# A change to a kernel

A Trainium2 kernel in raw Bass. Each change is traced through the code before it is run; then its result is given, and at the end why.

## The inputs

From the reference program:

~~~python
kernel_name = 'mk_rec_standalone_d1_rec_r8_7a23cd'
~~~

The reference program's inputs, by name, type and shape:

~~~text
r_dense_inputs: float32 [2048, 13]
r_sparse_inputs: int32 [2048, 26]
L0_rec_emb_tables: float32 [26, 12500, 64]
L0_rec_bot_W0: float32 [13, 512]
L0_rec_bot_b0: float32 [512]
L0_rec_bot_g0: float32 [512]
L0_rec_bot_beta0: float32 [512]
L0_rec_bot_W1: float32 [512, 256]
L0_rec_bot_b1: float32 [256]
L0_rec_bot_g1: float32 [256]
L0_rec_bot_beta1: float32 [256]
L0_rec_bot_W2: float32 [256, 64]
L0_rec_bot_b2: float32 [64]
L0_rec_bot_g2: float32 [64]
L0_rec_bot_beta2: float32 [64]
L0_rec_top_W0: float32 [415, 512]
L0_rec_top_b0: float32 [512]
L0_rec_top_g0: float32 [512]
L0_rec_top_beta0: float32 [512]
L0_rec_top_W1: float32 [512, 256]
L0_rec_top_b1: float32 [256]
L0_rec_top_g1: float32 [256]
L0_rec_top_beta1: float32 [256]
L0_rec_top_W2: float32 [256, 1]
L0_rec_top_b2: float32 [1]
L0_rec_top_g2: float32 [1]
L0_rec_top_beta2: float32 [1]
~~~

## The kernel

This version passes the check below. Parts that the changes do not touch are left out, as marked.

~~~python
from contextlib import ExitStack
import concourse.bass as bass
from concourse import mybir
F32 = mybir.dt.float32
F32R = mybir.dt.float32r
I32 = mybir.dt.int32
U32 = mybir.dt.uint32
ALU = mybir.AluOpType
ACT = mybir.ActivationFunctionType
P = 128
B = 2048
NF = 26
V = NF + 1
D = 64
VOCAB = 12500
DENSE = 13
H0, H1 = 512, 256
K0, K1 = H0 // P, H1 // P
EPS = 1e-5
QUAD = 32
NQ = P // QUAD
ZC = 7
UNIT = P // 2
PARTS = B // (2 * UNIT)
SLOTS = 3
LOOPS = (PARTS - 1) // SLOTS
LAST = PARTS - 1
LAST_SLOT = LAST % SLOTS
LAST_GROUPS = ((0, 8), (8, 12), (12, 13))
HALF = H0 // 2
TP = NF // 2
GROUP = 4
GROUPS = -(-TP // GROUP)
RX = UNIT // NQ
ZM = NF
CHUNK = 512
CHUNKS = B // CHUNK
CU = CHUNK // UNIT
PW = NF
FIRST_COLS = slice(0, SLOTS * PW)
LATER_COLS = slice(SLOTS * PW, PARTS * PW)
PARAMS = {}
# ... lines 43 to 47 left out
NPARAM = sum(w for _, w in PARAMS.values())
def group_pairs(g):
    return range(g * GROUP, min((g + 1) * GROUP, TP))
def quadrant_columns(q):
    return min(ZC, NF - ZC * q)
def rec_program(nc, idx, table, dense_t, params, identity, bw0, bw1, bw2, tw0x, twx, tw1, out):
    ctx = ExitStack()
    with ctx:
        def sb(name, shape, dt=F32):
            return ctx.enter_context(nc.sbuf_tensor(name, shape, dt))
        def ps(name, shape):
            return ctx.enter_context(nc.psum_tensor(name, shape, F32))
        def sem(name):
            return ctx.enter_context(nc.semaphore(name))
# ... lines 62 to 67 left out
        emb = sb("emb", [P, SLOTS, TP, 2, D])
        emb_last = emb[:, LAST_SLOT, :, :, :].rearrange("p k h d -> p (k h d)").rearrange(
            "p (h k d) -> p h k d", h=2, k=TP)
        TT = sb("TT", [P, 2, UNIT, V])
        Zs = sb("Zs", [P, ZC, 2 * UNIT])
        pre0 = sb("pre0", [P, 2, HALF])
        x_all = sb("x_all", [P, B])
        h0_block = sb("h0_block", [P, 2, CHUNK])
        h0_part = h0_block[:, 0, :].rearrange("p (k b) -> p k b", k=K0)
        hidden0 = {"hi": sb("hidden0_hi", [P, K0, B], F32R), "lo": sb("hidden0_lo", [P, K0, B], F32R)}
# ... lines 78 to 80 left out
        ident = sb("ident", [P, P])
        bw0_sb = sb("bw0_sb", [DENSE, H0])
        w1_sb = {"bot": sb("bw1_sb", [P, K0, H1]), "top": sb("tw1_sb", [P, K0, H1])}
        w1_scaled = {"hi": sb("w1_hi", [P, K0, H1], F32R), "lo": sb("w1_lo", [P, K0, H1], F32R)}
        bw2_sb = sb("bw2_sb", [P, K1, 2 * D])
        w2_scaled = sb("w2_scaled", [P, K1, 2 * D])
        tw0_sb = sb("tw0_sb", [P, ZC, H0])
        twx_sb = sb("twx_sb", [P, H0])
        stats = {("bot", 0): sb("stats_b0", [P, K0, CHUNKS, 6]), ("bot", 1): sb("stats_b1", [P, K1, CHUNKS, 6]),
                 ("bot", 2): sb("stats_b2", [P, 1, CHUNKS, 6]), ("top", 0): sb("stats_t0", [P, K0, PARTS, 6]),
                 ("top", 1): sb("stats_t1", [P, K1, CHUNKS, 6])}
# ... lines 92 to 103 left out
        logits = sb("logits", [P, CHUNK])
        logit_sum = sb("logit_sum", [P, 1])
        neg_mean = sb("neg_mean", [P, 1])
        logit_sq = sb("logit_sq", [P, CHUNK])
        sq_sum = sb("sq_sum", [P, 1])
        prob = sb("prob", [P, UNIT, CU])
        tr_bank = [ps("tr_bank%d" % k, [P, GROUP * P]) for k in range(2)]
        z_bank = [ps("z_bank%d" % k, [P, 512]) for k in range(2)]
        l0_bank = [ps("l0_bank%d" % k, [P, 512]) for k in range(K0)]
        last_tr_bank = [tr_bank[0], tr_bank[1], z_bank[1]]
        out_bank = [bank[:, :] for bank in l0_bank]
        small = tr_bank[1]
# ... lines 116 to 123 left out
        cleared = sem("cleared")
# ... lines 125 to 127 left out
        landed = [[sem("landed%d_%d" % (s, g)) for g in range(GROUPS)] for s in range(SLOTS)]
        landed_last = [[sem("landed_last%d_%d" % (h, g)) for g in range(len(LAST_GROUPS))] for h in range(2)]
        transposed = sem("transposed")
        tt_written = sem("tt_written")
        tt_x_written = sem("tt_x_written")
        z_started = sem("z_started")
        z_done = sem("z_done")
        z_taken_v = sem("z_taken_v")
        z_taken_a = sem("z_taken_a")
        l0_done = sem("l0_done")
        l0_relu = sem("l0_relu")
        top0_stats = sem("top0_stats")
        h0_hi = sem("h0_hi")
        h0_f32 = sem("h0_f32")
        h0_lo = {net: sem("h0_lo_" + net) for net in ("bot", "top")}
# ... lines 143 to 177 left out
        stored = sem("stored")
        def p_col(net, what, layer):
            at, width = PARAMS[net, what, layer]
            return par[:, at:at + width]
        def layer_width(net, layer):
            return PARAMS[net, "b", layer][1]
        def take_z(copy, bank, h, quadrants, x0=0, x1=RX):
            for j in quadrants:
                src = bank[QUAD * j:QUAD * j + V, x0 * ZM:x1 * ZM].rearrange("p (x c) -> p x c", c=ZM)
                for q in range(NQ):
                    w = quadrant_columns(q)
                    dst = Zs[QUAD * q:QUAD * q + V, 0:w, :].rearrange(
                        "p c (h x j) -> p h x j c", h=2, j=NQ)[:, h, x0:x1, j, :]
                    last = copy(dst, src[:, :, ZC * q:ZC * q + w])
            return last
        def last_blocks(g):
            k0, k1 = LAST_GROUPS[g]
            return [(k, min(k + 2, k1)) for k in range(k0, k1, 2)]
        def last_tt(copy, h, g, f):
            nb, n0 = len(last_blocks(g)), 2 * LAST_GROUPS[g][0]
            src = last_tr_bank[g][f * D:(f + 1) * D, 0:nb * P].rearrange("p (j e b) -> p j e b", j=nb, e=2)
            if g == len(LAST_GROUPS) - 1:
                return copy(TT[0:D, h, :, n0:n0 + 2].rearrange("p b e -> p e b"), src[:, 0, :, :])
            dst = TT[0:D, h, :, n0:n0 + 4 * nb].rearrange("p b (j n) -> p j n b", n=4)
            return copy(dst[:, :, 2 * f:2 * f + 2, :], src)
        def upper_copies(n):
            return n - n // len(LAST_GROUPS)
        def last_columns(h):
            return slice(LAST * 2 * UNIT + h * UNIT, LAST * 2 * UNIT + (h + 1) * UNIT)
        def act_copy(dst, src):
            return nc.scalar.activation(dst, src, ACT.Copy)
        block = ctx.enter_context(nc.Block())
        @block.sync
        def _(sp):
            sp.dma_start(idx_raw[:, FIRST_COLS], idx[:, FIRST_COLS]).then_inc(first_idx_loaded, 16)
            sp.dma_start(idx_raw[:, LATER_COLS], idx[:, LATER_COLS]).then_inc(idx_loaded, 16)
            sp.dma_start(dense_sb[:, :], dense_t).then_inc(bottom_loaded, 16)
            sp.dma_start(bw0_sb[:, :], bw0).then_inc(bottom_loaded, 16)
            sp.dma_start(par[:, :], params).then_inc(bottom_loaded, 16)
            sp.dma_start(w1_sb["bot"][:, :, :], bw1.rearrange("(k p) n -> p k n", p=P)).then_inc(bw1_loaded, 16)
            for dup in range(2):
                sp.dma_start(bw2_sb[:, :, dup * D:(dup + 1) * D],
                             bw2.rearrange("(k p) n -> p k n", p=P)).then_inc(bw1_loaded, 16)
            sp.dma_start(ident[:, :], identity).then_inc(ident_loaded, 16)
            sp.dma_start(tw0_sb[:, :, :], tw0x).then_inc(top_loaded, 16)
            sp.dma_start(twx_sb[:, :], twx).then_inc(top_loaded, 16)
            sp.dma_start(w1_sb["top"][:, :, :], tw1.rearrange("(k p) n -> p k n", p=P)).then_inc(top_loaded, 16)
            sp.wait_ge(prob_ready, 1)
            sp.dma_start(out, prob[0:P:QUAD, :, :].rearrange("p a b -> p (a b)")).then_inc(stored, 16)
            sp.wait_ge(stored, 16)
        @block.gpsimd
        def _(pool):
            for e in range(2):
                pool.iota(table_base[e * UNIT:(e + 1) * UNIT, :], pattern=[[2 * VOCAB, TP], [0, 2]],
                          base=e * VOCAB, channel_multiplier=0).then_inc(base_ready, 1)
            with pool.Fori(0, LOOPS) as it:
                for s in range(SLOTS):
                    pool.wait_ge(slot_open, it * SLOTS + (s + 1))
                    pool.sem_inc(part_started, 1)
                    for k in range(TP):
                        for h in range(2):
                            col = 2 * k + h
                            pool.indirect_dma_start(
                                out=emb[:, s, k, h, :], out_offset=None, in_=table,
                                in_offset=bass.IndirectOffsetOnAxis(ap=stage[:, s, col:col + 1], axis=0),
                            ).then_inc(landed[s][k // GROUP], 16)
            pool.wait_ge(slot_open, PARTS)
            pool.sem_inc(part_started, 1)
            for h in range(2):
                for g, (k0, k1) in enumerate(LAST_GROUPS):
                    for k in range(k0, k1):
                        col = 2 * k + h
                        pool.indirect_dma_start(
                            out=emb_last[:, h, k, :], out_offset=None, in_=table,
                            in_offset=bass.IndirectOffsetOnAxis(ap=stage[:, LAST_SLOT, col:col + 1], axis=0),
                        ).then_inc(landed_last[h][g], 16)
            for n, o in enumerate((0, 2, 1, 3)):
                pool.wait_ge(last_hi, n + 1)
                part = slice(LAST * 2 * UNIT, B)
                pool.tensor_tensor(hidden0["lo"][:, o, part], h0_part[:, o, :], hidden0["hi"][:, o, part],
                                   ALU.subtract).then_inc(last_lo, 1)
        @block.tensor
        def _(pe):
            def keep_clock(n, bank):
                for _ in range(n):
                    nc.tensor.matmul(bank[:, :], idle_operand[:, 0:P], idle_operand[:, :], start=True, stop=True)
            def layer_out(net, layer, k):
                if k >= len(out_bank):
                    pe.wait_ge(relu_done[net, layer], k - len(out_bank) + 1)
                return out_bank[k % len(out_bank)]
            def fold_shift(net, weights, layer, width):
                pe.wait_ge(coef_ready[net, layer], 1)
                shift = norm[net, layer][:, 9, :]
                kn = layer_width(net, layer)
                for o in range(width):
                    for k in range(kn):
                        mm = nc.tensor.matmul(small[:, o:o + 1], weights[:, k, o * P:(o + 1) * P],
                                              shift[:, k:k + 1], start=(k == 0), stop=(k == kn - 1))
                mm.then_inc(fold_done[net, layer], 1)
# ... lines 277 to 294 left out
                                nc.tensor.matmul(bank, w1_scaled["hi"][:, k, o * P:(o + 1) * P],
                                                 hidden0[part][:, k, ch * CHUNK:(ch + 1) * CHUNK],
                                                 start=(n == 0 and part == "hi"), stop=False)
# ... lines 298 to 300 left out
                            mm = nc.tensor.matmul(bank, w1_scaled["lo"][:, k, o * P:(o + 1) * P],
                                                  hidden0["hi"][:, k, ch * CHUNK:(ch + 1) * CHUNK],
                                                  start=False, stop=(n == K0 - 1))
# ... lines 304 to 315 left out
            pe.wait_ge(scaled_v["bot", 1], 1)
            pe.wait_ge(relu_done["bot", 1], CHUNKS * K1)
            for ch in range(CHUNKS):
                bank = layer_out("bot", 2, ch)
                for k in range(K1):
                    mm = nc.tensor.matmul(bank, w2_scaled[:, k, :], hidden1[:, k, ch * CHUNK:(ch + 1) * CHUNK],
                                          start=(k == 0), stop=(k == K1 - 1))
                mm.then_inc(mm_done["bot", 2], 1)
            pe.wait_ge(bias_ready["bot", 1], 1)
            pe.wait_ge(ident_loaded, 16)
            pe.wait_ge(top_loaded, 48)
            pe.wait_ge(cleared, 1)
            with pe.Fori(0, LOOPS) as it:
                for s in range(SLOTS):
                    i = it * SLOTS + s
                    for g in range(GROUPS):
                        pairs = group_pairs(g)
                        pe.wait_ge(landed[s][g], (it + 1) * (len(pairs) * 2 * 16))
                        if g >= 2:
                            pe.wait_ge(tt_written, i * GROUPS + (g - 1))
                        for c, k in enumerate(pairs):
                            tr = nc.tensor.transpose(tr_bank[g % 2][:, c * P:(c + 1) * P],
                                                     emb[:, s, k, :, :].rearrange("p h d -> p (h d)"),
                                                     ident[:, :])
                        tr.then_inc(transposed, 1)
                    pe.wait_ge(tt_written, (i + 1) * GROUPS)
                    pe.wait_ge(tt_x_written, i + 1)
                    pe.sem_inc(z_started, 1)
                    for h in range(2):
                        bank = z_bank[h]
                        for x in range(RX):
                            for j in range(NQ):
                                one = TT[h * D:(h + 1) * D, 0, x * NQ + j, :]
                                mm = nc.tensor.matmul(bank[QUAD * j:QUAD * j + V, x * ZM:(x + 1) * ZM],
                                                      one, one[:, 1:V], start=True, stop=True)
                        mm.then_inc(z_done, 1)
                    keep_clock(7, tr_bank[0])
                    pe.wait_ge(z_taken_v, (i + 1) * 2)
                    pe.wait_ge(z_taken_a, (i + 1) * 2)
                    for o in range(K0):
                        acc = l0_bank[o][:, 0:2 * UNIT]
                        cols = slice(o * P, (o + 1) * P)
                        nc.tensor.matmul(acc, twx_sb[:, cols], x_all[:, bass.ds(i * (2 * UNIT), 2 * UNIT)],
                                         start=True, stop=False)
                        for c in range(ZC):
                            mm = nc.tensor.matmul(acc, tw0_sb[:, c, cols], Zs[:, c, :],
                                                  start=False, stop=(c == ZC - 1))
                        mm.then_inc(l0_done, 1)
            def last_transposes(h, g):
                pe.wait_ge(landed_last[h][g], (LAST_GROUPS[g][1] - LAST_GROUPS[g][0]) * 16)
                for c, (k, k_end) in enumerate(last_blocks(g)):
                    tr = nc.tensor.transpose(last_tr_bank[g][0:(k_end - k) * D, c * P:(c + 1) * P],
                                             emb_last[:, h, k:k_end, :].rearrange("p k d -> p (k d)"),
                                             ident[:, :])
                tr.then_inc(last_transposed, 1)
            def last_z(h):
                pe.wait_ge(last_tt_v, (h + 1) * len(LAST_GROUPS))
                pe.wait_ge(last_tt_a, upper_copies((h + 1) * len(LAST_GROUPS)))
                pe.wait_ge(tt_x_written, PARTS)
                for y in range(2):
                    for x in range(y * RX // 2, (y + 1) * RX // 2):
                        for j in range(NQ):
                            one = TT[0:D, h, x * NQ + j, :]
                            mm = nc.tensor.matmul(z_bank[y][QUAD * j:QUAD * j + V, x * ZM:(x + 1) * ZM],
                                                  one, one[:, 1:V], start=True, stop=True)
                    mm.then_inc(last_z_done, 1)
            def last_layer0(h, t, columns):
                for c in columns:
                    for f in range(2):
                        acc = l0_bank[t][f * UNIT:(f + 1) * UNIT, 0:P]
                        cols = slice(f * HALF + t * P, f * HALF + (t + 1) * P)
                        if c < 0:
                            mm = nc.tensor.matmul(acc, x_all[:, last_columns(h)], twx_sb[:, cols],
                                                  start=True, stop=False)
                        else:
                            mm = nc.tensor.matmul(acc, Zs[:, c, h * UNIT:(h + 1) * UNIT],
                                                  tw0_sb[:, c, cols], start=False, stop=(c == ZC - 1))
                return mm
            def last_back(h, t, copied, relu):
                pe.wait_ge(copied, h + 1)
                if h > 0:
                    pe.wait_ge(relu, h)
                nc.tensor.transpose(l0_bank[2 + t][:, 0:P], pre0[:, h, t * P:(t + 1) * P],
                                    ident[:, :]).then_inc(last_backs, 1)
            def last_layer0_with_back(h):
                pe.wait_ge(last_taken_v, (h + 1) * 2)
                pe.wait_ge(last_taken_a, (h + 1) * 2)
                last_layer0(h, 0, range(-1, ZC)).then_inc(last_l0, 1)
                last_layer0(h, 1, range(-1, 3))
                last_back(h, 0, pre0_a, last_relu_a)
                last_layer0(h, 1, range(3, ZC)).then_inc(last_l0, 1)
# ... lines 407 to 448 left out
        def _(act):
            def relu_blocks(net, layer, blocks, dest, bias):
                for n, (o, ch) in enumerate(blocks):
                    act.wait_ge(mm_done[net, layer], n + 1)
                    nc.scalar.activation(dest[:, o, ch * CHUNK:(ch + 1) * CHUNK], out_bank[n % len(out_bank)],
                                         ACT.Relu, bias=bias[:, o:o + 1]).then_inc(relu_done[net, layer], 1)
            def std(net, layer, var, ready, count):
                act.wait_ge(ready, count)
                nc.scalar.activation(norm[net, layer][:, 1, 0:layer_width(net, layer)], var, ACT.Sqrt,
                                     bias=eps_col[:, :]).then_inc(std_ready[net, layer], 1)
            def layer_std(net, layer):
                std(net, layer, moments[net, layer][:, 0:layer_width(net, layer), 1], bn_step[net, layer], 1)
            def layer1(net):
                layer_std(net, 0)
                act.wait_ge(scale_ready[net, 0], 1)
                for k in range(K0 // 2, K0):
                    nc.scalar.activation(w1_scaled["hi"][:, k, :], w1_sb[net][:, k, :], ACT.Copy,
                                         scale=norm[net, 0][:, 8, k:k + 1]).then_inc(scaled_a[net, 0], 1)
                act.wait_ge(bias_ready[net, 0], 1)
                relu_blocks(net, 1, [(o, ch) for ch in range(CHUNKS) for o in range(K1)], hidden1, bias1[net])
            act.wait_ge(bottom_loaded, 48)
            for n in range(CHUNKS * K0):
# ... lines 471 to 477 left out
                nc.scalar.activation(h0_block[:, n % 2, :], bank, ACT.Relu,
                                     bias=bias).then_inc(relu_done["bot", 0], 1)
            act.wait_ge(bw1_loaded, 48)
            layer1("bot")
            layer_std("bot", 1)
            act.wait_ge(bias_ready["bot", 1], 1)
            relu_blocks("bot", 2, [(0, ch) for ch in range(CHUNKS)], x_all[:, :].rearrange("p (a b) -> p a b", a=1),
                        bias2["bot"])
            layer_std("bot", 2)
            act.wait_ge(coef_ready["bot", 2], 1)
            nc.scalar.activation(x_all[:, :], x_all[:, :], ACT.Identity, scale=norm["bot", 2][:, 8, 0:1],
                                 bias=norm["bot", 2][:, 9, 0:1]).then_inc(x_ready, 1)
            act.wait_ge(x_ready, 1)
            act.wait_ge(cleared, 1)
            with act.Fori(0, LOOPS) as it:
                for s in range(SLOTS):
                    i = it * SLOTS + s
                    for h in range(2):
                        half = slice(h * D, (h + 1) * D)
                        last = nc.scalar.activation(TT[half, 0, :, NF:V].rearrange("p b v -> p (b v)"),
                                                    x_all[half, bass.ds(i * (2 * UNIT) + h * UNIT, UNIT)],
                                                    ACT.Copy)
                    last.then_inc(tt_x_written, 1)
                    for h in range(2):
                        act.wait_ge(z_done, i * 2 + (h + 1))
                        take_z(act_copy, z_bank[h], h, (2, 3)).then_inc(z_taken_a, 1)
                    for o in range(K0):
                        act.wait_ge(l0_done, i * K0 + (o + 1))
                        nc.scalar.activation(h0_part[:, o, :], l0_bank[o][:, 0:2 * UNIT], ACT.Relu,
                                             bias=p_col("top", "b", 0)[:, o:o + 1]).then_inc(h0_f32, 1)
                        nc.scalar.activation(hidden0["hi"][:, o, bass.ds(i * (2 * UNIT), 2 * UNIT)],
                                             l0_bank[o][:, 0:2 * UNIT], ACT.Relu,
                                             bias=p_col("top", "b", 0)[:, o:o + 1]).then_inc(l0_relu, 1)
            for h in range(2):
                last = nc.scalar.activation(TT[0:D, h, :, NF:V].rearrange("p b v -> p (b v)"),
                                            x_all[0:D, last_columns(h)], ACT.Copy)
            last.then_inc(tt_x_written, 1)
            def last_upper(h, g):
                act.wait_ge(last_transposed, h * len(LAST_GROUPS) + g + 1)
                last_tt(act_copy, h, g, 1).then_inc(last_tt_a, 1)
            for h in range(2):
                for g in range(h, len(LAST_GROUPS) - 1):
# ... lines 520 to 539 left out
            layer_std("top", 1)
            act.wait_ge(logits_done, 1)
            act.wait_ge(bias_ready["top", 1], 1)
            nc.scalar.activation(logits[:, :], out_bank[0], ACT.Relu, bias=bias2["top"][:, :],
                                 accum_out=logit_sum[:, :]).then_inc(logit_summed, 1)
            act.wait_ge(logit_summed, 1)
            act.wait_ge(mean_ready, 1)
            nc.scalar.activation(logit_sq[:, :], logits[:, :], ACT.Square, bias=neg_mean[:, :],
                                 accum_out=sq_sum[:, :]).then_inc(sq_summed, 1)
            std("top", 2, out_bank[2][:, 0:1], sqmean_done, 1)
            act.wait_ge(coef_ready["top", 2], 1)
            nc.scalar.activation(prob[:, :, :].rearrange("p b u -> p u b"),
                                 logits[:, :].rearrange("p (u b) -> p u b", u=CU), ACT.Sigmoid,
                                 scale=norm["top", 2][:, 8, 0:1],
                                 bias=norm["top", 2][:, 9, 0:1]).then_inc(prob_ready, 1)
        @block.vector
        def _(dve):
            def chain(semaphore, count):
                done = [count]
                def step(ins):
                    done[0] += 1
                    ins.then_inc(semaphore, 1)
                    dve.wait_ge(semaphore, done[0])
                return step
            def block_stats(net, layer, blocks, src):
                for n, (o, ch) in enumerate(blocks):
                    dve.wait_ge(relu_done[net, layer], n + 1)
                    last = nc.vector.bn_stats(stats[net, layer][:, o, ch, :],
                                              src[:, o, ch * CHUNK:(ch + 1) * CHUNK])
                last.then_inc(stats_done[net, layer], 1)
                dve.wait_ge(stats_done[net, layer], 1)
# ... lines 571 to 582 left out
            def aggregate(net, layer, blocks):
                for k in blocks:
                    last = nc.vector.bn_aggr(moments[net, layer][:, k, :],
                                             stats[net, layer][:, k, :, :].rearrange("p a b -> p (a b)"))
                return last
            def coefficients(net, layer, scale_weights=None, blocks=None):
                v = norm[net, layer]
                w = layer_width(net, layer)
                step = chain(bn_step[net, layer], 0)
                step(aggregate(net, layer, range(w) if blocks is None else blocks))
                mean, var = moments[net, layer][:, 0:w, 0], moments[net, layer][:, 0:w, 1]
                step(nc.vector.tensor_scalar_add(v[:, 0, 0:w], var, EPS))
                scale_of(net, layer, step)
                if scale_weights:
                    scale_weights()
                step(nc.vector.tensor_tensor(v[:, 7, 0:w], v[:, 8, 0:w], mean, ALU.mult))
                nc.vector.tensor_tensor(v[:, 9, 0:w], p_col(net, "beta", layer), v[:, 7, 0:w],
                                        ALU.subtract).then_inc(coef_ready[net, layer], 1)
            def layer1(net, blocks=None):
                def scale_w1():
                    for k in range(K0 // 2):
                        nc.vector.tensor_scalar_mul(w1_scaled["hi"][:, k, :], w1_sb[net][:, k, :],
                                                    norm[net, 0][:, 8, k:k + 1]).then_inc(scaled_v[net, 0], 1)
                    for k, hi, count in ((0, scaled_v, 1), (2, scaled_a, 1), (1, scaled_v, 2), (3, scaled_a, 2)):
                        dve.wait_ge(hi[net, 0], count)
                        nc.vector.scalar_tensor_tensor(
                            out=w1_scaled["lo"][:, k, :], in0=w1_sb[net][:, k, :], scalar=norm[net, 0][:, 8, k:k + 1],
                            in1=w1_scaled["hi"][:, k, :], op0=ALU.mult, op1=ALU.subtract).then_inc(w1_lo[net], 1)
# ... lines 611 to 623 left out
            def make_rows(step, cols):
                step(nc.vector.tensor_scalar(idx_neg[:, cols], idx_raw[:, cols], 0.0, float(VOCAB),
                                             ALU.is_lt, ALU.mult))
                step(nc.vector.tensor_tensor(idx_wrapped[:, cols], idx_raw[:, cols], idx_neg[:, cols], ALU.add))
                step(nc.vector.tensor_scalar(idx_clamped[:, cols], idx_wrapped[:, cols], 0.0, float(VOCAB - 1),
                                             ALU.max, ALU.min))
            def stage_part(s, cols):
                nc.vector.tensor_tensor(stage[:, s, :], idx_clamped[:, cols], table_base[:, :],
                                        ALU.add).then_inc(slot_open, 1)
# ... lines 633 to 637 left out
                stage_part(s, slice(s * PW, (s + 1) * PW))
            dve.wait_ge(idx_loaded, 16)
            make_rows(step, LATER_COLS)
            nc.vector.memset(Zs[:, :, :], 0.0).then_inc(cleared, 1)
            nc.vector.memset(idx_clamped[:, PARTS * PW:(PARTS + SLOTS) * PW], 0.0).then_inc(consts_ready, 1)
            nc.vector.memset(idle_operand[:, :], 0.0).then_inc(consts_ready, 1)
            nc.vector.memset(ones[:, :], 1.0).then_inc(consts_ready, 1)
            nc.vector.memset(eps_col[:, :], EPS).then_inc(consts_ready, 1)
            nc.vector.memset(mean_of[:, :], 1.0 / (QUAD * B)).then_inc(consts_ready, 1)
            dve.wait_ge(consts_ready, 5)
            dve.wait_ge(bottom_loaded, 48)
# ... lines 649 to 654 left out
                nc.vector.tensor_tensor(hidden0["lo"][:, o, cols], h0_block[:, n % 2, :],
                                        hidden0["hi"][:, o, cols], ALU.subtract).then_inc(h0_lo["bot"], 1)
# ... lines 657 to 660 left out
            for k in range(K1):
                last = nc.vector.tensor_scalar_mul(w2_scaled[:, k, :], bw2_sb[:, k, :], norm["bot", 1][:, 8, k:k + 1])
            last.then_inc(scaled_v["bot", 1], 1)
            dve.wait_ge(fold_done["bot", 1], 1)
            nc.vector.tensor_tensor(bias2["bot"][:, :], small[:, 0:1], p_col("bot", "b", 2),
                                    ALU.add).then_inc(bias_ready["bot", 1], 1)
            block_stats("bot", 2, [(0, ch) for ch in range(CHUNKS)], x_all[:, :].rearrange("p (a b) -> p a b", a=1))
            coefficients("bot", 2)
            dve.wait_ge(cleared, 1)
            with dve.Fori(0, LOOPS) as it:
                for s in range(SLOTS):
                    i = it * SLOTS + s
                    for g in range(GROUPS):
                        n0, w = 2 * group_pairs(g)[0], 2 * len(group_pairs(g))
                        dve.wait_ge(transposed, i * GROUPS + (g + 1))
                        nc.vector.tensor_copy(
                            TT[:, 0, :, n0:n0 + w].rearrange("p b n -> p n b"),
                            tr_bank[g % 2][:, 0:w * UNIT].rearrange("p (n b) -> p n b", n=w),
                        ).then_inc(tt_written, 1)
                    stage_part(s, bass.ds((i + SLOTS) * PW, PW))
                    for h in range(2):
                        dve.wait_ge(z_done, i * 2 + (h + 1))
                        take_z(nc.vector.tensor_copy, z_bank[h], h, (0, 1)).then_inc(z_taken_v, 1)
                    for o in range(K0):
                        dve.wait_ge(l0_relu, i * K0 + (o + 1))
                        nc.vector.bn_stats(stats["top", 0][:, o, bass.ds(i, 1), :].rearrange("p a b -> p (a b)"),
                                           h0_part[:, o, :]).then_inc(top0_stats, 1)
                        part = bass.ds(i * (2 * UNIT), 2 * UNIT)
                        nc.vector.tensor_tensor(hidden0["lo"][:, o, part], h0_part[:, o, :],
                                                hidden0["hi"][:, o, part], ALU.subtract).then_inc(h0_lo["top"], 1)
            def last_stats(o):
                nc.vector.bn_stats(stats["top", 0][:, o, LAST, :], h0_part[:, o, :]).then_inc(top0_stats, 1)
            def last_lower(h, g):
                dve.wait_ge(last_transposed, h * len(LAST_GROUPS) + g + 1)
                last_tt(nc.vector.tensor_copy, h, g, 0).then_inc(last_tt_v, 1)
            def last_take(h):
                for y in range(2):
                    dve.wait_ge(last_z_done, h * 2 + y + 1)
                    take_z(nc.vector.tensor_copy, z_bank[y], h, (0, 1), y * RX // 2,
                           (y + 1) * RX // 2).then_inc(last_taken_v, 1)
            def last_pre0(h):
                dve.wait_ge(last_l0, h * 2 + 2)
                nc.vector.tensor_copy(pre0[:, h, P:HALF], l0_bank[1][:, 0:P]).then_inc(pre0_v, 1)
            def last_relu(h):
                dve.wait_ge(last_backs, h * 2 + 2)
                for f in range(2):
                    o = 2 * f + 1
                    last = nc.vector.tensor_scalar(h0_part[:, o, h * UNIT:(h + 1) * UNIT],
                                                   l0_bank[3][:, f * UNIT:(f + 1) * UNIT],
                                                   p_col("top", "b", 0)[:, o:o + 1], 0.0, ALU.add, ALU.max)
                last.then_inc(last_relu_v, 1)
# ... lines 712 to 732 left out
            def scale_w2():
                for k in range(K1):
                    last = nc.vector.tensor_scalar(tw2_rep[:, k, :], ones[:, 0:QUAD],
                                                   p_col("top", "W", 2)[:, k:k + 1],
                                                   norm["top", 1][:, 8, k:k + 1], ALU.mult, ALU.mult)
                last.then_inc(scaled_v["top", 1], 1)
            coefficients("top", 1, scale_w2)
            dve.wait_ge(coef_ready["top", 1], 1)
            nc.vector.tensor_tensor(shift_w2[:, :], norm["top", 1][:, 9, 0:K1], p_col("top", "W", 2),
                                    ALU.mult).then_inc(scaled_v["top", 1], 1)
            dve.wait_ge(fold_done["top", 1], 1)
            nc.vector.tensor_tensor(bias2["top"][:, :], small[:, 8:9], p_col("top", "b", 2),
                                    ALU.add).then_inc(bias_ready["top", 1], 1)
# ... lines 746 to 750 left out
            nc.vector.tensor_scalar_add(v[:, 0, 0:1], out_bank[2][:, 0:1], EPS).then_inc(bn_step["top", 2], 1)
            scale_of("top", 2, chain(bn_step["top", 2], 1))
            nc.vector.tensor_scalar(v[:, 9, 0:1], neg_mean[:, :], v[:, 8, 0:1], p_col("top", "beta", 2),
                                    ALU.mult, ALU.add).then_inc(coef_ready["top", 2], 1)
def kernel(**inputs):
# ... lines 756 to 758 left out
    from concourse.bass_utils import run_bass_kernel_spmd as run
    def get(name):
        return np.ascontiguousarray(inputs[name])
    def columns(vec):
        return vec.reshape(-1, P).T
    dense_t = get("r_dense_inputs").reshape(CHUNKS, UNIT, CU, DENSE).transpose(3, 0, 2, 1).reshape(DENSE, B)
    idx = get("r_sparse_inputs").reshape(CHUNKS, UNIT, CU // 2, 2, TP, 2)
    idx = idx.transpose(5, 1, 0, 2, 4, 3).reshape(P, PARTS * PW)
    params = np.zeros((P, NPARAM), np.float32)
    for (net, what, layer), (at, width) in PARAMS.items():
        vec = get("L0_rec_%s_%s%d" % (net, what, layer)).reshape(-1)
        if vec.size < P:
            vec = np.tile(vec, P // vec.size)
# ... lines 772 to 789 left out
    args = [nc.dram_tensor(k, a.shape, mb.dt.from_np(a.dtype), kind="ExternalInput").ap() for k, a in arrays.items()]
    out = nc.dram_tensor("out", (CHUNKS, CHUNK), mb.dt.float32, kind="ExternalOutput").ap()
# ... lines 792 to 795 left out
~~~

## The check

Each version is built for the chip and then run in the instruction-level simulator with its race detector on. The run must end, and the outputs must be finite and agree with the reference within bounds. A version can fail by a data race, a semaphore race, a deadlock, NaN or inf, wrong values, a read of memory that it has not written, or a refusal by the build. The simulator fills memory that was never written with NaN and refuses most reads of bytes that still belong to an earlier tile. The race detector takes semaphore waits and drains, with what follows from them, as order. Queue order serves between TensorE's matmuls and transposes, except in the row-tile case below; on another engine it does not order a compute instruction's write after an earlier compute instruction's read, whatever the distance. It also counts as data races, when nothing orders them, two engines on one PSUM bank and 32-partition quadrant, reads included; two matmuls from different row tiles of one tiling mode into one bank and quadrant; and two Pool instructions in which different Q7 cores both read or both write the same 16 partitions, the cores being counted from each operand's start partition. A wait on an engine's compute instruction covers its earlier compute instructions. Most reads of SBUF or PSUM bytes last written under another tensor's name are refused, padding included.

## Change 1, to the kernel above

~~~diff
--- before.py
+++ after.py
@@ -33,6 +33,10 @@
 GROUPS = -(-TP // GROUP)
 RX = UNIT // NQ
 ZM = NF
+VP = QUAD
+ZB = 4
+SETS = 2
+XB = 2 * RX // SETS // ZB
 CHUNK = 512
 CHUNKS = B // CHUNK
 CU = CHUNK // UNIT
@@ -68,8 +72,8 @@
         emb = sb("emb", [P, SLOTS, TP, 2, D])
         emb_last = emb[:, LAST_SLOT, :, :, :].rearrange("p k h d -> p (k h d)").rearrange(
             "p (h k d) -> p h k d", h=2, k=TP)
-        TT = sb("TT", [P, 2, UNIT, V])
-        Zs = sb("Zs", [P, ZC, 2 * UNIT])
+        TT = sb("TT", [P, 2, UNIT, VP])
+        Zs = sb("Zs", [P, SLOTS, ZC, 2 * UNIT])
         pre0 = sb("pre0", [P, 2, HALF])
         x_all = sb("x_all", [P, B])
         h0_block = sb("h0_block", [P, 2, CHUNK])
@@ -106,10 +110,12 @@
         neg_mean = sb("neg_mean", [P, 1])
         logit_sq = sb("logit_sq", [P, CHUNK])
         sq_sum = sb("sq_sum", [P, 1])
-        prob = sb("prob", [P, UNIT, CU])
+        prob = sb("prob", [P, CHUNK])
         tr_bank = [ps("tr_bank%d" % k, [P, GROUP * P]) for k in range(2)]
-        z_bank = [ps("z_bank%d" % k, [P, 512]) for k in range(2)]
-        l0_bank = [ps("l0_bank%d" % k, [P, 512]) for k in range(K0)]
+        z_set = ps("z_set", [P, ZB * 512])
+        z_bank = [z_set[:, k * 512:(k + 1) * 512] for k in range(ZB)]
+        l0_pair = [ps("l0_pair%d" % k, [P, 512]) for k in range(2)]
+        l0_bank = [l0_pair[0], l0_pair[1], z_bank[2], z_bank[3]]
         last_tr_bank = [tr_bank[0], tr_bank[1], z_bank[1]]
         out_bank = [bank[:, :] for bank in l0_bank]
         small = tr_bank[1]
@@ -181,12 +187,25 @@
             return par[:, at:at + width]
         def layer_width(net, layer):
             return PARAMS[net, "b", layer][1]
+        def l0_block_of(o):
+            return l0_pair[o // 2][:, (o % 2) * P:(o % 2 + 1) * P]
+        def take_set(copy, s, t, quadrants):
+            for j in quadrants:
+                src = z_set[QUAD * j:QUAD * j + V, :].rearrange("p (k w) -> p k w", k=ZB)[
+                    :, :, 0:XB * NQ * ZM].rearrange("p k (u m) -> p k u m", m=NQ * ZM)
+                for q in range(NQ):
+                    w = quadrant_columns(q)
+                    dst = Zs[QUAD * q:QUAD * q + V, s, 0:w, t * UNIT:(t + 1) * UNIT].rearrange(
+                        "p c (k u j) -> p k u j c", k=ZB, j=NQ)[:, :, :, j, :]
+                    at = j * ZM + ZC * q
+                    last = copy(dst, src[:, :, :, at:at + w])
+            return last
         def take_z(copy, bank, h, quadrants, x0=0, x1=RX):
             for j in quadrants:
                 src = bank[QUAD * j:QUAD * j + V, x0 * ZM:x1 * ZM].rearrange("p (x c) -> p x c", c=ZM)
                 for q in range(NQ):
                     w = quadrant_columns(q)
-                    dst = Zs[QUAD * q:QUAD * q + V, 0:w, :].rearrange(
+                    dst = Zs[QUAD * q:QUAD * q + V, LAST_SLOT, 0:w, :].rearrange(
                         "p c (h x j) -> p h x j c", h=2, j=NQ)[:, h, x0:x1, j, :]
                     last = copy(dst, src[:, :, ZC * q:ZC * q + w])
             return last
@@ -223,7 +242,7 @@
             sp.dma_start(twx_sb[:, :], twx).then_inc(top_loaded, 16)
             sp.dma_start(w1_sb["top"][:, :, :], tw1.rearrange("(k p) n -> p k n", p=P)).then_inc(top_loaded, 16)
             sp.wait_ge(prob_ready, 1)
-            sp.dma_start(out, prob[0:P:QUAD, :, :].rearrange("p a b -> p (a b)")).then_inc(stored, 16)
+            sp.dma_start(out, prob[0:P:QUAD, :]).then_inc(stored, 16)
             sp.wait_ge(stored, 16)
         @block.gpsimd
         def _(pool):
@@ -324,43 +343,65 @@
             pe.wait_ge(bias_ready["bot", 1], 1)
             pe.wait_ge(ident_loaded, 16)
             pe.wait_ge(top_loaded, 48)
-            pe.wait_ge(cleared, 1)
-            with pe.Fori(0, LOOPS) as it:
+            pe.wait_ge(cleared, 2)
+            def part_transposes(it, i, s):
+                for g in range(GROUPS):
+                    pairs = group_pairs(g)
+                    pe.wait_ge(landed[s][g], (it + 1) * (len(pairs) * 2 * 16))
+                    if g >= 2:
+                        pe.wait_ge(tt_written, i * GROUPS + (g - 1))
+                    for c, k in enumerate(pairs):
+                        tr = nc.tensor.transpose(tr_bank[g % 2][:, c * P:(c + 1) * P],
+                                                 emb[:, s, k, :, :].rearrange("p h d -> p (h d)"),
+                                                 ident[:, :])
+                    tr.then_inc(transposed, 1)
+            def part_set(t):
+                for n in range(RX // SETS):
+                    k, g = divmod(n, XB)
+                    x = t * RX // SETS + n
+                    for h in range(2):
+                        four = TT[h * D:(h + 1) * D, 0, x * NQ:(x + 1) * NQ, :]
+                        mm = nc.tensor.matmul(z_bank[h * ZB // 2 + k][:, g * NQ * ZM:(g + 1) * NQ * ZM],
+                                              four.rearrange("p b n -> p (b n)"),
+                                              four[:, :, 1:V], start=True, stop=True)
+                mm.then_inc(z_done, 1)
+            def part_layer0(i, s):
+                for o in range(K0):
+                    cols = slice(o * P, (o + 1) * P)
+                    nc.tensor.matmul(l0_block_of(o), twx_sb[:, cols], x_all[:, bass.ds(i * (2 * UNIT), 2 * UNIT)],
+                                     start=True, stop=False)
+                    for c in range(ZC):
+                        mm = nc.tensor.matmul(l0_block_of(o), tw0_sb[:, c, cols], Zs[:, s, c, :],
+                                              start=False, stop=(c == ZC - 1))
+                    mm.then_inc(l0_done, 1)
+            def part(it, s, first=False):
+                i = it * SLOTS + s
+                part_transposes(it, i, s)
+                pe.wait_ge(tt_written, (i + 1) * GROUPS)
+                pe.wait_ge(tt_x_written, i + 1)
+                if not first:
+                    pe.wait_ge(z_taken_v, i * SETS)
+                    pe.wait_ge(z_taken_a, i * SETS)
+                pe.sem_inc(z_started, 1)
+                part_set(0)
+                if not first:
+                    if not (isinstance(i, int) and i == 1):
+                        pe.wait_ge(l0_relu, i * K0 - K0)
+                        pe.sem_inc(z_started, 1)
+                    part_layer0(i - 1, (s - 1) % SLOTS)
+                pe.wait_ge(z_taken_v, i * SETS + 1)
+                pe.wait_ge(z_taken_a, i * SETS + 1)
+                pe.sem_inc(z_started, 1)
+                part_set(1)
+            for s in range(SLOTS):
+                part(0, s, first=(s == 0))
+            with pe.Fori(1, LOOPS) as it:
                 for s in range(SLOTS):
-                    i = it * SLOTS + s
-                    for g in range(GROUPS):
-                        pairs = group_pairs(g)
-                        pe.wait_ge(landed[s][g], (it + 1) * (len(pairs) * 2 * 16))
-                        if g >= 2:
-                            pe.wait_ge(tt_written, i * GROUPS + (g - 1))
-                        for c, k in enumerate(pairs):
-                            tr = nc.tensor.transpose(tr_bank[g % 2][:, c * P:(c + 1) * P],
-                                                     emb[:, s, k, :, :].rearrange("p h d -> p (h d)"),
-                                                     ident[:, :])
-                        tr.then_inc(transposed, 1)
-                    pe.wait_ge(tt_written, (i + 1) * GROUPS)
-                    pe.wait_ge(tt_x_written, i + 1)
-                    pe.sem_inc(z_started, 1)
-                    for h in range(2):
-                        bank = z_bank[h]
-                        for x in range(RX):
-                            for j in range(NQ):
-                                one = TT[h * D:(h + 1) * D, 0, x * NQ + j, :]
-                                mm = nc.tensor.matmul(bank[QUAD * j:QUAD * j + V, x * ZM:(x + 1) * ZM],
-                                                      one, one[:, 1:V], start=True, stop=True)
-                        mm.then_inc(z_done, 1)
-                    keep_clock(7, tr_bank[0])
-                    pe.wait_ge(z_taken_v, (i + 1) * 2)
-                    pe.wait_ge(z_taken_a, (i + 1) * 2)
-                    for o in range(K0):
-                        acc = l0_bank[o][:, 0:2 * UNIT]
-                        cols = slice(o * P, (o + 1) * P)
-                        nc.tensor.matmul(acc, twx_sb[:, cols], x_all[:, bass.ds(i * (2 * UNIT), 2 * UNIT)],
-                                         start=True, stop=False)
-                        for c in range(ZC):
-                            mm = nc.tensor.matmul(acc, tw0_sb[:, c, cols], Zs[:, c, :],
-                                                  start=False, stop=(c == ZC - 1))
-                        mm.then_inc(l0_done, 1)
+                    part(it, s)
+            pe.wait_ge(z_taken_v, LAST * SETS)
+            pe.wait_ge(z_taken_a, LAST * SETS)
+            pe.wait_ge(l0_relu, (LAST - 1) * K0)
+            part_layer0(LAST - 1, (LAST - 1) % SLOTS)
             def last_transposes(h, g):
                 pe.wait_ge(landed_last[h][g], (LAST_GROUPS[g][1] - LAST_GROUPS[g][0]) * 16)
                 for c, (k, k_end) in enumerate(last_blocks(g)):
@@ -377,7 +418,7 @@
                         for j in range(NQ):
                             one = TT[0:D, h, x * NQ + j, :]
                             mm = nc.tensor.matmul(z_bank[y][QUAD * j:QUAD * j + V, x * ZM:(x + 1) * ZM],
-                                                  one, one[:, 1:V], start=True, stop=True)
+                                                  one[:, 0:V], one[:, 1:V], start=True, stop=True)
                     mm.then_inc(last_z_done, 1)
             def last_layer0(h, t, columns):
                 for c in columns:
@@ -388,7 +429,7 @@
                             mm = nc.tensor.matmul(acc, x_all[:, last_columns(h)], twx_sb[:, cols],
                                                   start=True, stop=False)
                         else:
-                            mm = nc.tensor.matmul(acc, Zs[:, c, h * UNIT:(h + 1) * UNIT],
+                            mm = nc.tensor.matmul(acc, Zs[:, LAST_SLOT, c, h * UNIT:(h + 1) * UNIT],
                                                   tw0_sb[:, c, cols], start=False, stop=(c == ZC - 1))
                 return mm
             def last_back(h, t, copied, relu):
@@ -488,26 +529,35 @@
             nc.scalar.activation(x_all[:, :], x_all[:, :], ACT.Identity, scale=norm["bot", 2][:, 8, 0:1],
                                  bias=norm["bot", 2][:, 9, 0:1]).then_inc(x_ready, 1)
             act.wait_ge(x_ready, 1)
-            act.wait_ge(cleared, 1)
-            with act.Fori(0, LOOPS) as it:
+            act.wait_ge(cleared, 2)
+            def part_relu(i):
+                for o in range(K0):
+                    act.wait_ge(l0_done, i * K0 + (o + 1))
+                    nc.scalar.activation(h0_part[:, o, :], l0_block_of(o), ACT.Relu,
+                                         bias=p_col("top", "b", 0)[:, o:o + 1]).then_inc(h0_f32, 1)
+                    nc.scalar.activation(hidden0["hi"][:, o, bass.ds(i * (2 * UNIT), 2 * UNIT)],
+                                         l0_block_of(o), ACT.Relu,
+                                         bias=p_col("top", "b", 0)[:, o:o + 1]).then_inc(l0_relu, 1)
+            def part(i, s, first=False):
+                for h in range(2):
+                    half = slice(h * D, (h + 1) * D)
+                    x_cols = x_all[half, bass.ds(i * (2 * UNIT), 2 * UNIT)].rearrange(
+                        "p (t h b) -> p t h b", t=SETS, h=2)[:, :, h, :]
+                    last = nc.scalar.activation(
+                        TT[half, 0, :, NF:V].rearrange("p (t b) v -> p t (b v)", t=SETS), x_cols, ACT.Copy)
+                last.then_inc(tt_x_written, 1)
+                act.wait_ge(z_done, i * SETS + 1)
+                take_set(act_copy, s, 0, (2, 3)).then_inc(z_taken_a, 1)
+                if not first:
+                    part_relu(i - 1)
+                act.wait_ge(z_done, i * SETS + 2)
+                take_set(act_copy, s, 1, (2, 3)).then_inc(z_taken_a, 1)
+            for s in range(SLOTS):
+                part(s, s, first=(s == 0))
+            with act.Fori(1, LOOPS) as it:
                 for s in range(SLOTS):
-                    i = it * SLOTS + s
-                    for h in range(2):
-                        half = slice(h * D, (h + 1) * D)
-                        last = nc.scalar.activation(TT[half, 0, :, NF:V].rearrange("p b v -> p (b v)"),
-                                                    x_all[half, bass.ds(i * (2 * UNIT) + h * UNIT, UNIT)],
-                                                    ACT.Copy)
-                    last.then_inc(tt_x_written, 1)
-                    for h in range(2):
-                        act.wait_ge(z_done, i * 2 + (h + 1))
-                        take_z(act_copy, z_bank[h], h, (2, 3)).then_inc(z_taken_a, 1)
-                    for o in range(K0):
-                        act.wait_ge(l0_done, i * K0 + (o + 1))
-                        nc.scalar.activation(h0_part[:, o, :], l0_bank[o][:, 0:2 * UNIT], ACT.Relu,
-                                             bias=p_col("top", "b", 0)[:, o:o + 1]).then_inc(h0_f32, 1)
-                        nc.scalar.activation(hidden0["hi"][:, o, bass.ds(i * (2 * UNIT), 2 * UNIT)],
-                                             l0_bank[o][:, 0:2 * UNIT], ACT.Relu,
-                                             bias=p_col("top", "b", 0)[:, o:o + 1]).then_inc(l0_relu, 1)
+                    part(it * SLOTS + s, s)
+            part_relu(LAST - 1)
             for h in range(2):
                 last = nc.scalar.activation(TT[0:D, h, :, NF:V].rearrange("p b v -> p (b v)"),
                                             x_all[0:D, last_columns(h)], ACT.Copy)
@@ -548,8 +598,7 @@
                                  accum_out=sq_sum[:, :]).then_inc(sq_summed, 1)
             std("top", 2, out_bank[2][:, 0:1], sqmean_done, 1)
             act.wait_ge(coef_ready["top", 2], 1)
-            nc.scalar.activation(prob[:, :, :].rearrange("p b u -> p u b"),
-                                 logits[:, :].rearrange("p (u b) -> p u b", u=CU), ACT.Sigmoid,
+            nc.scalar.activation(prob[:, :], logits[:, :], ACT.Sigmoid,
                                  scale=norm["top", 2][:, 8, 0:1],
                                  bias=norm["top", 2][:, 9, 0:1]).then_inc(prob_ready, 1)
         @block.vector
@@ -638,7 +687,8 @@
                 stage_part(s, slice(s * PW, (s + 1) * PW))
             dve.wait_ge(idx_loaded, 16)
             make_rows(step, LATER_COLS)
-            nc.vector.memset(Zs[:, :, :], 0.0).then_inc(cleared, 1)
+            nc.vector.memset(Zs[:, :, :, :], 0.0).then_inc(cleared, 1)
+            nc.vector.memset(TT[:, :, :, V:VP], 0.0).then_inc(cleared, 1)
             nc.vector.memset(idx_clamped[:, PARTS * PW:(PARTS + SLOTS) * PW], 0.0).then_inc(consts_ready, 1)
             nc.vector.memset(idle_operand[:, :], 0.0).then_inc(consts_ready, 1)
             nc.vector.memset(ones[:, :], 1.0).then_inc(consts_ready, 1)
@@ -666,28 +716,36 @@
                                     ALU.add).then_inc(bias_ready["bot", 1], 1)
             block_stats("bot", 2, [(0, ch) for ch in range(CHUNKS)], x_all[:, :].rearrange("p (a b) -> p a b", a=1))
             coefficients("bot", 2)
-            dve.wait_ge(cleared, 1)
-            with dve.Fori(0, LOOPS) as it:
+            dve.wait_ge(cleared, 2)
+            def part_stats(i):
+                for o in range(K0):
+                    dve.wait_ge(l0_relu, i * K0 + (o + 1))
+                    nc.vector.bn_stats(stats["top", 0][:, o, bass.ds(i, 1), :].rearrange("p a b -> p (a b)"),
+                                       h0_part[:, o, :]).then_inc(top0_stats, 1)
+                    cols = bass.ds(i * (2 * UNIT), 2 * UNIT)
+                    nc.vector.tensor_tensor(hidden0["lo"][:, o, cols], h0_part[:, o, :],
+                                            hidden0["hi"][:, o, cols], ALU.subtract).then_inc(h0_lo["top"], 1)
+            def part(i, s, first=False):
+                for g in range(GROUPS):
+                    n0, w = 2 * group_pairs(g)[0], 2 * len(group_pairs(g))
+                    dve.wait_ge(transposed, i * GROUPS + (g + 1))
+                    nc.vector.tensor_copy(
+                        TT[:, 0, :, n0:n0 + w].rearrange("p b n -> p n b"),
+                        tr_bank[g % 2][:, 0:w * UNIT].rearrange("p (n b) -> p n b", n=w),
+                    ).then_inc(tt_written, 1)
+                stage_part(s, bass.ds((i + SLOTS) * PW, PW))
+                dve.wait_ge(z_done, i * SETS + 1)
+                take_set(nc.vector.tensor_copy, s, 0, (0, 1)).then_inc(z_taken_v, 1)
+                if not first:
+                    part_stats(i - 1)
+                dve.wait_ge(z_done, i * SETS + 2)
+                take_set(nc.vector.tensor_copy, s, 1, (0, 1)).then_inc(z_taken_v, 1)
+            for s in range(SLOTS):
+                part(s, s, first=(s == 0))
+            with dve.Fori(1, LOOPS) as it:
                 for s in range(SLOTS):
-                    i = it * SLOTS + s
-                    for g in range(GROUPS):
-                        n0, w = 2 * group_pairs(g)[0], 2 * len(group_pairs(g))
-                        dve.wait_ge(transposed, i * GROUPS + (g + 1))
-                        nc.vector.tensor_copy(
-                            TT[:, 0, :, n0:n0 + w].rearrange("p b n -> p n b"),
-                            tr_bank[g % 2][:, 0:w * UNIT].rearrange("p (n b) -> p n b", n=w),
-                        ).then_inc(tt_written, 1)
-                    stage_part(s, bass.ds((i + SLOTS) * PW, PW))
-                    for h in range(2):
-                        dve.wait_ge(z_done, i * 2 + (h + 1))
-                        take_z(nc.vector.tensor_copy, z_bank[h], h, (0, 1)).then_inc(z_taken_v, 1)
-                    for o in range(K0):
-                        dve.wait_ge(l0_relu, i * K0 + (o + 1))
-                        nc.vector.bn_stats(stats["top", 0][:, o, bass.ds(i, 1), :].rearrange("p a b -> p (a b)"),
-                                           h0_part[:, o, :]).then_inc(top0_stats, 1)
-                        part = bass.ds(i * (2 * UNIT), 2 * UNIT)
-                        nc.vector.tensor_tensor(hidden0["lo"][:, o, part], h0_part[:, o, :],
-                                                hidden0["hi"][:, o, part], ALU.subtract).then_inc(h0_lo["top"], 1)
+                    part(it * SLOTS + s, s)
+            part_stats(LAST - 1)
             def last_stats(o):
                 nc.vector.bn_stats(stats["top", 0][:, o, LAST, :], h0_part[:, o, :]).then_inc(top0_stats, 1)
             def last_lower(h, g):
@@ -761,9 +819,16 @@
         return np.ascontiguousarray(inputs[name])
     def columns(vec):
         return vec.reshape(-1, P).T
-    dense_t = get("r_dense_inputs").reshape(CHUNKS, UNIT, CU, DENSE).transpose(3, 0, 2, 1).reshape(DENSE, B)
-    idx = get("r_sparse_inputs").reshape(CHUNKS, UNIT, CU // 2, 2, TP, 2)
-    idx = idx.transpose(5, 1, 0, 2, 4, 3).reshape(P, PARTS * PW)
+    dense_t = get("r_dense_inputs").T
+    sparse = get("r_sparse_inputs").reshape(PARTS, 2 * UNIT, TP, 2)
+    idx = np.empty((2, UNIT, PARTS, TP, 2), np.int32)
+    for i in range(PARTS):
+        if i < LAST:
+            part = sparse[i].reshape(SETS, 2, UNIT // SETS, TP, 2).transpose(4, 0, 2, 3, 1)
+        else:
+            part = sparse[i].reshape(2, UNIT, TP, 2).transpose(3, 1, 2, 0)
+        idx[:, :, i] = part.reshape(2, UNIT, TP, 2)
+    idx = idx.reshape(P, PARTS * PW)
     params = np.zeros((P, NPARAM), np.float32)
     for (net, what, layer), (at, width) in PARAMS.items():
         vec = get("L0_rec_%s_%s%d" % (net, what, layer)).reshape(-1)
~~~

### Trace

1. Hunks in order.
- Constants: VP=32, ZB=4, SETS=2, XB=2·16//2//4=4.
- TT rows padded to 32; Zs gains a slot axis.
- prob flat; z_set is one four-bank PSUM tensor; l0_pair has two banks; l0_bank=[pair0, pair1, z_bank2, z_bank3].
- New l0_block_of (two blocks per bank), take_set; take_z writes Zs[LAST_SLOT].
- Output DMA flat.
- PE loop: part_transposes, part_set, part_layer0 delayed one part; keep_clock dropped; waits on z_taken_v/a, l0_relu, cleared=2.
- last_z uses one[:, 0:V]; last_layer0 reads Zs[LAST_SLOT].
- ACT loop: part_relu(i-1) between the two take_set calls; strided x copy into TT.
- Sigmoid flat.
- DVE memsets: Zs, TT padding.
- DVE loop: part_stats(i-1) between the takes.
- Host: new dense and index order.

2. Constants. UNIT=64, PARTS=16, LOOPS=5, LAST=15, LAST_SLOT=0, TP=13, GROUPS=4, RX=16, K0=4. Parts 0..2 are unrolled and Fori(1,5) covers 3..14.

3. PSUM space. tr_bank 2×[128,512] fp32 = 2 banks, z_set 2048 fp32 = 4 banks, l0_pair 2. The total of 8 banks fits exactly, as before (2+2+4).

4. SBUF growth per partition. TT: 2·64·5·4 = 2560 B. Zs: 2·7·128·4 = 7168 B. Growth is about 9.5 KiB. Several allocations are left out, so the total cannot be formed.

5. part_set shapes. n=0..7, k=n//4, g=n%4, x=t·8+n. The stationary operand `four` is [64, 4·32=128], contiguous, so the output spans 128 partitions. The moving operand is [64,4,26] = 104 columns, and g·104+104 ≤ 416 ≤ 512. Padding columns 27..31 of TT are written by `memset(TT[:, :, :, V:VP], 0.0)` and covered by `pe.wait_ge(cleared, 2)`. Columns 0..25 come from tt_written and column 26 from tt_x_written, so no unwritten read. Row tiles: h=0 (partitions 0..63) writes banks 0,1 and h=1 writes banks 2,3, so the two row tiles never share a bank.

6. take_set indices. src is [27, k=4, u=4, 104], sliced at j·26+7q, width ≤7. For j=3, q=3, w=5 the slice is 99..104, in range. The destination column is t·64+k·16+u·4+j. With bank k=2h+k', this is t·64+h·32+(k'·16+u·4+j), and TT sample b=x·4+j = t·32+k'·16+u·4+j. ACT's `"p (t h b) -> p t h b"` copy and the host's `reshape(SETS, 2, UNIT // SETS, ...)` use the same (t,h,b) order. The mapping agrees, so natural sample order explains the flat prob. DVE reads quadrants 0,1 and ACT quadrants 2,3, so no shared quadrant.

7. z_set reuse. Does part_set overwrite unread results? For i=1, set 0 waits `z_taken_v ≥ 2`, `z_taken_a ≥ 2`, which are both takes of part 0. Set 1 waits for 3, the take of set 0. For i=14 the values are 28 and 29. For i=0, banks 2,3 were out_bank for the bottom layer 2. x_ready follows those relus on ACT and `tt_x_written ≥ 1` follows x_ready, which orders them.

8. TT column 26. ACT part i+1 writes it after `act.wait_ge(z_done, i*SETS+2)`, which covers both sets' reads. DVE's TT copies for part i+1 follow the same wait on DVE. Both are ordered.

9. Zs slots. part_layer0(i-1) reads slot (s-1)%3 after z_taken ≥ 2i, so it is complete. The slot is rewritten in part i+2 after z_done 2(i+2)+1, whose matmul is queued on PE after that layer0, and the wait covers earlier PE instructions.

10. l0_pair across parts. Layer0 of part i-1 overwrites blocks read by relu of part i-2. `pe.wait_ge(l0_relu, i*K0-K0)` gives 4 at i=2, all relus of part 0. The tail uses (LAST-1)·4=56, the relus of parts 0..13. This closes reuse between parts.

11. l0_pair within a part. Formerly each o had its own bank `l0_bank[o]`. Now `l0_pair[o // 2][:, (o % 2) * P:(o % 2 + 1) * P]` puts o=0 and o=1 in one bank, both over all 128 partitions. Take PE part i=1, running part_layer0(0, 0):
- o=0: eight matmuls into pair0 columns 0..127, then `mm.then_inc(l0_done, 1)` gives 1.
- o=1: eight matmuls into pair0 columns 128..255 follow, with no wait between.
- ACT in part 1, after `z_done ≥ 3` and its take, runs part_relu(0): `act.wait_ge(l0_done, 1)`, then two activations read pair0 columns 0..127.

Is that read ordered against o=1's writes? ACT's waits so far are z_done=3, from part_set(0) queued before layer0, and l0_done=1. Neither covers o=1's matmuls. In the other direction, PE has no wait on l0_relu or h0_f32 inside part_layer0. Its next waits, z_taken ≥ 3, come after all four blocks. So a TensorE write and a ScalarE read touch the same bank and all four quadrants with nothing between them. The Trainium skill, "PSUM — Partial Sum Buffer", states that different columns of one bank and quadrant still collide, and the check counts such a pair as a data race. The same holds for o=2 and o=3 in pair1, and in every part 0..14. The missing order does not depend on timing.

12. Accumulation bits. o=1's start=True clears the bits of the bank after group 0's last matmul, since PE matmuls run in program order, and data stay. Values are unaffected.

13. h0_part. ACT's relu(i) overwrites what DVE's part_stats(i-1) read in DVE part i. ACT waits l0_done from layer0(i), issued in PE part i+1 after `z_taken_v ≥ 2(i+1)`. That increment is DVE's second take of part i, queued after part_stats(i-1), and the wait covers it.

14. tr_bank. Groups 0,1 of part i+1 follow `tt_written ≥ (i+1)·4`, waited on in part i. Removing keep_clock(7, tr_bank[0]) removes no wait.

15. Deadlock. PE part i needs z_taken=2i+1, given before relu and stats. ACT's relu(i-1) needs layer0(i-1), which needs l0_relu from ACT part i-1. No cycle forms. Counts end at l0_done=60, tt_x_written=15 and z_taken=30, as in the old loop. z_started gains extra increments, and no printed line waits on it.

16. Last part. The aliasing of l0_bank[2], [3] with z_set, and the use of z_bank[1] as last_tr_bank, depend on PE and ACT lines that are left out, so they are not judged. They come after part 1 in any case.

17. Weighing. No printed operand breaks a space or shape limit that could be summed. Steps 5–10 and 12–15 close, most of them on quoted waits. The unordered bank sharing of step 11 arises on every schedule, first at part_layer0(0) against part_relu(0) in l0_pair0, well before the tail. The forecast is a data race of the PSUM bank-conflict kind.

Verdict before the run: it fails with a data race (chance of passing: 4 in 100).

### Result

The version failed with a data race.

~~~text
PsumBankConflict: PSUM bank conflict (core 0): Activation READ(l0_pair0) and the earlier PE WRITE(l0_pair0) both use PSUM bank 6, partitions 0-31, and nothing orders them: the earlier instruction is PE instruction #214 and engine Activation is only synchronized with PE instructions through #206.
Prior Instruction I-689 :  PE Matmult out=[dt.float32@l0_pair0_set+128:[[512, 128], [1, 128]]] in=[dt.float32@Zs_set+768:[[2688, 128], [1, 128]], dt.float32@tw0_sb_set+3200:[[3584, 128], [1, 128]]] start_tensor_calc=False stop_tensor_calc=True tile_size=(128, 128) tile_position=(0, 0)  update:S[l0_done]++1
Current Instruction I-1761 : ACT Activation wait:S[l0_done]>=1 out=[dt.float32@h0_block_set:[[1024, 128], [1, 128]]] in=[dt.float32@l0_pair0_set:[[512, 128], [1, 128]], dt.float32@par_set+21:[[44, 128], [1, 1]], 1, 0] func=ActivationFunctionType.Relu  update:S[h0_f32]++1
~~~

## Trying a fix

Step 11 found this: PE #214, the o=1 block closing at `l0_pair0` column 128 (`Zs` slot 0), meets ACT's o=0 read under `l0_done>=1`, which reaches only #206. ACT must await both blocks of a pair, for `l0_pair1` too.

~~~diff
--- before.py
+++ after.py
@@ -533,5 +533,5 @@
             def part_relu(i):
                 for o in range(K0):
-                    act.wait_ge(l0_done, i * K0 + (o + 1))
+                    act.wait_ge(l0_done, i * K0 + (o // 2 + 1) * 2)
                     nc.scalar.activation(h0_part[:, o, :], l0_block_of(o), ACT.Relu,
                                          bias=p_col("top", "b", 0)[:, o:o + 1]).then_inc(h0_f32, 1)
~~~

The waits become 2, 2, 4, 4 beyond `i * K0`, so ACT reads a pair only after its last matmul, while PE may write the other bank. Before the next part PE already waits on `l0_relu`. No count or space changes, and PE issues all four blocks without waiting on their relus, so no deadlock follows. The remaining risk is a second fault in the last part, where left-out lines use the aliased `z_set` banks. Chance of passing: 84 in 100.

The patched version passed the check.

The pass confirms that waiting for 2, 2, 4, 4 beyond `i * K0` orders both pairs, the tail's `part_relu(LAST - 1)` included; the patched version was not run on a chip. The patch cures the fault and keeps the change. It gives up the overlap of a pair's first relu with its second block's matmuls. The forecast's risk in left-out last-part lines was a guess, and no fault showed there. No other printed place had to change for the pass. The wait on `l0_relu` that the try relies on stands inside the next part, before its `part_layer0`, and not before that part's transposes and first set.

## Why change 1 failed

The rule is that two engines may not use one PSUM bank and 32-partition quadrant at once, even at disjoint columns. It comes from the check's stated terms and agrees with the Trainium skill, "PSUM — Partial Sum Buffer". Before the change each `l0_bank[o]` was a bank of its own.

A chip would be harmed where the accesses overlap: that page reports `PSUM_COLLISION`, status 1004, and mostly wrong data for colliding reads (not run).

The trace in hindsight. Step 11 decided it, and its eight matmuls per block match the instruction gap in the message. Step 4 left the SBUF total unformed and step 16 left the last-part aliasing of `z_set` unjudged, both because of left-out lines. The patched version differs in one wait and adds no space, so the space fits and that aliasing passes the simulator. The conflict for o=2 and o=3 in pair1 was not reached in the failing run; the patched wait covers it too.

To carry over. When a change packs several matmul outputs that each had a PSUM bank into column ranges of one bank, check each reader's semaphore value against the TensorE writes that follow into the same bank and quadrant; disjoint columns do not separate them.
